# A change to a kernel

A Trainium2 kernel in raw Bass for eight cores. Each change is traced through the code before it is run; then its result is given, and at the end why.

## The inputs

From the reference program:

~~~python
kernel_name = 'mk_conv_preact_d4_conv_nchw128_921e75'
~~~

The reference program's inputs, by name, type and shape, before any split over the cores:

~~~text
x: float32 [4, 128, 128, 128]
L0_conv_ln_w: float32 [128]
L0_conv_ln_b: float32 [128]
L0_conv_W_in: float32 [512, 128]
L0_conv_conv_w: float32 [256, 4]
L0_conv_conv_b: float32 [256]
L0_conv_W_xproj: float32 [40, 256]
L0_conv_W_dt: float32 [256, 8]
L0_conv_b_dt: float32 [256]
L0_conv_A_log: float32 [256, 16]
L0_conv_D: float32 [256]
L0_conv_W_out: float32 [128, 256]
L1_conv_w_kg: float32 [36, 32, 3, 3]
L1_conv_b_kg: float32 [36]
L1_conv_w_pw: float32 [128, 32, 1, 1]
L1_conv_b_pw: float32 [128]
L2_conv_weight: float32 [8, 128, 128, 3, 3]
L2_conv_bias_e: float32 [8, 128]
L2_conv_fc_w: float32 [8, 128]
L2_conv_fc_b: float32 [8]
L2_conv_se_w1: float32 [16, 128]
L2_conv_se_w2: float32 [128, 16]
L3_conv_weight: float32 [128, 128, 3, 3]
L3_conv_conv_bias: float32 [128]
L3_conv_bias: float32 [1]
~~~

## The kernel

This version passes the check below. Parts that the changes do not touch are left out, as marked.

~~~python
from contextlib import ExitStack
import numpy as np
import concourse.bass as bass
from concourse import mybir
from concourse.bass import ds
F32 = mybir.dt.float32
F32R = mybir.dt.float32r
ALU = mybir.AluOpType
ACT = mybir.ActivationFunctionType
CORES = 8
BATCH, C, H, W = 4, 128, 128, 128
ROWS = 4
T = ROWS * W
# ... lines 14 to 16 left out
HALVES = 2
DS = 16
D_CONV = 4
QUADS = 4
STATES = 4
GROUPS = DS // STATES
UNITS = HALVES * GROUPS
NUNITS = UNITS * TILES
X_BUFS, DA_BANKS, ZS_BUFS, U_BUFS = 5, 3, 3, 2
# ... lines 26 to 28 left out
PAIRS = W // 2
# ... lines 30 to 41 left out
AT = {
    "norm_in": -12, "variance": -11, "xn": -10, "xc1": -10, "xc0": -9, "silu": -8,
    "xdbl": -7, "dt": -6, "delta": -5, "du": -4, "rep0": -4, "rep1": -2,
# ... lines 45 to 47 left out
FIRST, LAST = min(AT.values()), NUNITS - UNITS + max(AT.values())
def steps():
    return range(FIRST, LAST + 1)
def tile_at(w, stage):
    t, left = divmod(w - AT[stage], UNITS)
# ... lines 53 to 55 left out
def on_pool(q):
    return q % UNITS in (1, 3, 5)
POOLED = [sum(on_pool(j) for j in range(n)) for n in range(NUNITS + 1)]
# ... lines 59 to 62 left out
def held(q):
    return q % UNITS == UNITS - 1
def due(q):
    return q + 2 if on_pool(q) or held(q) else q + 1
def shape_tables():
# ... lines 68 to 72 left out
    for n in range(DS):
        state_sel[C_ROW + STATES * (n % STATES) + n // STATES, n] = 1.0
    sum_sel = np.kron(np.eye(C // QUADS), np.ones((STATES, 1)))
# ... lines 76 to 112 left out
def build(nc, io, out):
    ctx = ExitStack()
    with ctx:
        def sb(name, shape, dt=F32):
            return ctx.enter_context(nc.sbuf_tensor(name, shape, dt))
        def sem(name):
            return ctx.enter_context(nc.semaphore(name))
# ... lines 120 to 122 left out
        c_sel = sb("c_sel", [C, GROUPS, C])
        sum_sel = sb("sum_sel", [C, C // QUADS])
        hl = [sb(f"hl{p}", [C, T], F32R) for p in range(2)]
        w_c = sb("w_c", [C, D_CONV, HALVES * C])
# ... lines 127 to 131 left out
        a_neg = sb("a_neg", [C, UNITS * QUADS])
        state = sb("state", [C, UNITS * QUADS])
        cols = sb("cols", [C, 64])
        (ln_w, ln_b, eps_gn, b_kg, b_pw, b_e, b_l3, b_one) = (cols[:, k:k + 1] for k in range(8))
# ... lines 136 to 141 left out
        w_sum, u_bias = (cols[:, lo:lo + 8].rearrange("p (k h) -> p k h", h=HALVES) for lo in (40, 48))
# ... lines 143 to 156 left out
        def quads(n):
            return take(QUADS * n).rearrange("p (d t) -> p d t", d=QUADS)
        chain = [quads(T) for _ in range(X_BUFS)]
        delta_rep, du_rep = ([quads(T) for _ in range(HALVES)] for _ in range(2))
        b_sb = [take(T) for _ in range(GROUPS)]
        c_sb = {g: take(T) for g in (1, 3)}
        u, zs = [halves() for _ in range(U_BUFS)], [halves() for _ in range(ZS_BUFS)]
        delta, tmp = halves(), halves()
        du = tmp
        xn = take(T + D_CONV)[:, 0:T + D_CONV - 1]
        g_tile = xn[:, D_CONV - 1:]
# ... lines 168 to 170 left out
        conv_rows = arena0[:, 4 * C:4 * C + D_CONV * HALVES * C].rearrange("p (k c) -> p k c", k=D_CONV)
# ... lines 172 to 210 left out
        by_column = [v[:, 0:ROWS * PADW].rearrange("p (r w) -> p r w", r=ROWS) for v in v_parts]
        shift_rounded = v_parts[0][:, ROWS * PADW:ROWS * PADW + 3 * C].rearrange("p (k m) -> p k m", k=3)
        with nc.sbuf_tensor("over", [C, RING * TAPS * T], F32) as over:
            prods = [over[:, TAPS * T * p:TAPS * T * (p + 1)].rearrange("p (k t) -> p k t", k=TAPS) for p in range(2)]
            row_t, g_norm = ([over[:, T * (k + lo):T * (k + lo + 1)] for k in range(SPECTRUM_RING)]
                             for lo in (0, SPECTRUM_RING))
            dft_w = over[:, TAPS * T:TAPS * T + TILES * C].rearrange("p (t c) -> p t c", t=TILES)
            x_tap = prods[1]
        v_parts += [sb(f"v_part{2 + k}", [C, SIZE], F32R)[:, :] for k in range(2)]
        v_hl = [[transformed(v_parts[2 * p + k]) for k in range(2)] for p in range(2)]
        v_win = [transformed(v) for v in (sb("v_win", [C, SIZE])[:, :], dft_flat[:, 18 * C:18 * C + SIZE])]
        assert 3 * SIZE <= TAPS * T
        bank = [ctx.enter_context(nc.psum_tensor(f"bank{k}", [C, T], F32)) for k in range(8)]
        work0, work1 = bank[0], bank[1]
        da_ps, c_ps, mid_ps, y_ps = bank[0:DA_BANKS], bank[3], bank[4:6], bank[6:8]
        o_ps = bank[1:4] + bank[6:7]
        low_ps = bank[2:4]
        conv_ps = {2: ((bank[2], bank[3]), (bank[4], bank[5])), 3: ((bank[4], bank[5]), (bank[7], bank[0]))}
        names = """weights_in kernels_in late_in prep_pool prep_dve prep_pe prep_act
# ... lines 230 to 236 stand in the diff
            avg_ready se1_ps se1_ready se2_ps seexp_ready seadd_ready se_ready
            w_rounded w_split w_halved w_mixed win2 v_ready2 v_high2 v_low2 conv2_ready mid_ready2 mixed2 conv2_done x2_upd
            g3_upper g3_lower rowt_ps rowt_ready dftw_ps dftw_ready dftt_ready spec_ps
            xt_ready rot1_done o_ps o_ready ta_ready low_ps low_ready
            own_rows win3 v_ready3 v_high3 v_low3 conv3_ready mid_ready3 mixed3 conv3_done out_ready pads_done""".split()
        S = {n: sem(n) for n in names}
# ... lines 243 to 248 stand in the diff
        def tiles(tile, count=TILES):
            for i in range(count):
                tile(i, i % 2, min(i, 2), min(count - 1 - i, 2))
        loads = [
            (square[:, :], io["t_square"]), (w_in_raw, io["w_in"]), (conv_rows, io["conv_rows"].partition_broadcast(C)),
            (w_x[:, :, :], io["w_x"]), (w_dt[:, :, :], io["w_dt"]), (w_out[:, :, :], io["w_out"]),
            (a_neg[:, :], io["a_log"]), (conv_w, io["conv_w"]), (ln_w, io["ln_w"]), (ln_b, io["ln_b"]),
            (conv_b, io["conv_b"]), (dt_b, io["b_dt"]), (d_skip, io["d"]),
            (b_kg[0:36, :], io["b_kg"]), (b_kg[64:100, :], io["b_kg"]), (b_pw, io["b_pw"]),
            (b_e, io["b_e"]), (b_l3, io["b_l3"]), (b_one, io["b_one"].partition_broadcast(C)),
            (state_sel_raw, io["t_state_sel"]), (sum_sel[:, :], io["t_sum_sel"]),
        ]
        loaded = 16 * len(loads)
        late = [
            (w2, io["w2"]), (w3, io["w3"]), (se_w1, io["se_w1"]), (se_w2, io["se_w2"]),
            (tab_a, io["t_ta"]), (tab_b, io["t_tb"]), (fw, io["t_fw"]), (fh, io["t_fh"]),
            (rot, io["t_rot"].partition_broadcast(C)), (lower_half, io["lower_half"].partition_broadcast(C)),
        ]
        LATE = 16 * len(late)
# ... lines 268 to 273 stand in the diff
            sp.sem_inc(S["x1_upd"], RING)
            sp.sem_inc(S["prod1_ready"], BC_BANKS)
            for k in range(8):
                if k == 4:
                    sp.wait_ge(S["weights_in"], loaded)
                sp.dma_start(xres[:, W + 2048 * k:W + 2048 * (k + 1)],
                             io["x"][:, 2048 * k:2048 * (k + 1)]).then_inc(x_first[k], 16)
            def replicate(t, h, src, dst, signal):
# ... lines 282 to 287 stand in the diff
                    sp.dma_start(dst[s::STATES, :], part).then_inc(signal, 16)
            for w in steps():
                for g in range(GROUPS):
                    t = tile_at(w, f"b{g}")
                    if t is not None:
                        sp.wait_ge(S["dts_ready"], t + 1)
                        if t:
                            sp.wait_ge(S["drive_ready"], UNITS * (t - 1) + GROUPS + g + 1)
                        spread(b_sb[g], t, B_ROW + g, b_in[g])
                for g in c_sb:
                    t = tile_at(w, f"c{g}")
                    if t is not None:
                        sp.wait_ge(S["dts_ready"], t + 1)
                        if t:
                            sp.wait_ge(S["pprod_ready"], pooled(UNITS * (t - 1) + GROUPS + g + 1))
# ... lines 303 to 309 stand in the diff
                        replicate(t, h, delta, delta_rep, delta_in)
                        sp.wait_ge(S["du_ready"], t + 1)
                        if t:
                            sp.wait_ge(S["drive_ready"], UNITS * (t - 1) + GROUPS * (h + 1))
                        replicate(t, h, du, du_rep, du_in)
            sp.wait_ge(S["xc_ready"], HALVES * TILES)
            for dst, src in kernels:
                sp.dma_start(dst, src).then_inc(S["kernels_in"], 16)
            sp.wait_ge(S["x0_upd"], TILES)
            for dst, src in late:
                sp.dma_start(dst, src).then_inc(S["late_in"], 16)
            for i in range(TILES):
                sp.wait_ge(S["dftw_ready"], i + 1)
                sp.dma_start(dft_wt[ROWS * i:ROWS * (i + 1), :, :], dft_w[:, i, :]).then_inc(S["dftt_ready"], 16)
            def store(i, p, seen, left):
                sp.wait_ge(S["out_ready"], i + 1)
                sp.dma_start(out[:, T * i:T * (i + 1)], out_buf[p]).then_inc(stored[p], 16)
            tiles(store, OWN)
            for p in range(2):
                sp.wait_ge(stored[p], 16 * (OWN // 2))
        @block.tensor
        def _(pe):
            def mm(dst, lhs, rhs, start=True, stop=True):
                return pe.matmul(dst, lhs, rhs, start=start, stop=stop)
            pe.wait_ge(S["weights_in"], loaded)
            for k in range(4):
                last_mm = mm(bank[2][:, k:k + 1], w_in_raw[:, C * k:C * (k + 1)], ln_b)
            last_mm.then_inc(S["prep_pe"], 1)
            def group_norm(layer):
                s = layer + 1
                pe.wait_ge(S["mv_ready"], s)
                mm(work0[:, 0:1], groupmat, mv[:, 0:1]).then_inc(S["gmean_ps"], 1)
# ... lines 342 to 348 stand in the diff
                pe.wait_ge(S["dts_ready"], t + 1)
                if vectored(q):
                    pe.wait_ge(S["prod_ready"], vectored(q))
                mm(c_ps[:, :], c_sel[:, k % GROUPS, :], dts[t % 2]).then_inc(S["cbc_ready"], 1)
            def skip(t, h):
                pe.wait_ge(S["u_ready"], HALVES * (t + 1))
                if t:
                    pe.wait_ge(S["gate_done"], HALVES * (t - 1) + h + 1)
                mm(y_ps[h][:, :], w_skip[:, h, :], u[t % U_BUFS][:, h, :], stop=False).then_inc(S["skip_done"], 1)
            def sums(q):
                h, n = divmod(q % UNITS, GROUPS)
                if on_pool(q):
                    pe.wait_ge(S["pprod_ready"], pooled(q + 1))
                else:
                    pe.wait_ge(S["prod_ready"], vectored(q + 1))
                for d in range(QUADS):
                    m = mm(y_ps[h][32 * d:32 * (d + 1), :], sum_sel[:, :], chain[q % X_BUFS][:, d, :],
                           start=False, stop=(n == GROUPS - 1))
                m.then_inc(S["sums_done"], 1)
            def convolved(t, h):
                pe.wait_ge(S["xn_ready"], t + 1)
                for k in range(D_CONV):
                    m = mm(mid_ps[h][:, :], w_c[:, k, C * h:C * (h + 1)], xn[:, k:k + T],
                           start=(k == 0), stop=(k == D_CONV - 1))
                m.then_inc(S["xc_ready"], 1)
            for w in steps():
                t = tile_at(w, "silu")
                if t is not None:
                    for n, h in enumerate((1, 0)):
# ... lines 378 to 384 stand in the diff
                        sums(q)
                for h in range(HALVES):
                    t = tile_at(w, f"skip{h}")
                    if t is not None:
                        skip(t, h)
                t = tile_at(w, "project")
                if t is not None:
                    pe.wait_ge(S["gate_done"], HALVES * (t + 1))
                    pe.wait_ge(S["delta_ready"], min(t + 3, TILES))
                    mm(mid_ps[1][:, :], ident, px(t), stop=False)
                    for h in range(HALVES):
                        m = mm(mid_ps[1][:, :], w_out[:, h, :], zs[t % ZS_BUFS][:, h, :], start=False, stop=(h == 1))
                    m.then_inc(S["proj_ready"], 1)
                t = tile_at(w, "norm_in")
                if t is not None:
                    pe.wait_ge(S["g_ready"], t + 1)
                    if t:
                        pe.wait_ge(S["delta_ready"], t)
                    mm(mid_ps[0][:, :], center, g_tile).then_inc(S["cen_ready"], 1)
                t = tile_at(w, "variance")
                if t is not None:
                    pe.wait_ge(S["sq_ready"], t + 1)
                    if t >= 3:
                        pe.wait_ge(S["x0_upd"], t - 2)
                    mm(mid_ps[1][:, :], meanmat, sq).then_inc(S["var_ready"], 1)
                for h in range(HALVES):
                    t = tile_at(w, f"xc{h}")
                    if t is not None:
                        convolved(t, h)
                t = tile_at(w, "xdbl")
                if t is not None:
                    pe.wait_ge(S["zs_ready"], HALVES * t + 1)
                    for h in range(HALVES):
                        m = mm(mid_ps[1][:, :], w_x[:, h, :], u[t % U_BUFS][:, h, :], start=(h == 0), stop=(h == 1))
                    m.then_inc(S["xdbl_ready"], 1)
                t = tile_at(w, "dt")
                if t is not None:
                    pe.wait_ge(S["zs_ready"], HALVES * (t + 1))
# ... lines 423 to 428 stand in the diff
                if ky == 0:
                    pe.wait_ge(S["win1"], t + 1)
                m = mm(bank[2][:, :].rearrange("p (r w) -> p r w", r=ROWS), w_kg[:, ky, :],
                       win[t % WINS1][:, ky:ky + ROWS, 1:W + 1], start=(ky == 0), stop=(ky == 2))
                if ky == 2:
                    m.then_inc(S["bycol_ps"], 1)
            def join_columns(t, part):
                pe.wait_ge(S["byhigh_ready" if part == 0 else "bylow_ready"], t + 1)
                for kx in range(3):
                    m = mm(bank[3][:, :].rearrange("p (r w) -> p r w", r=ROWS), shift_rounded[:, kx, :],
                           by_column[part][:, :, kx:kx + W], start=(part == 0 and kx == 0), stop=(part == 1 and kx == 2))
                if part == 1:
                    m.then_inc(S["kern_ready"], 1)
            def pointwise(t, p):
                pe.wait_ge(S["x1_upd"], t + 1)
                mm(bank[p][:, :], w_pw[:, :], prods[p][:, TAPS - 1, :], stop=False)
                pe.wait_ge(S["sump_ready"], t + 1)
                mm(bank[p][:, :], w_pw[:, :], prods[p][:, 0, :], start=False).then_inc(S["pw_ready"], 1)
# ... lines 447 to 456 left out
            for part in range(2):
                join_columns(0, part)
# ... lines 459 to 483 left out
            def conv(t, p, layer, stop=True):
# ... lines 485 to 487 left out
                for c in range(len(PRODUCTS)):
                    dst = conv_ps[layer][p][c // 2][:, ROWS * PAIRS * (c % 2):ROWS * PAIRS * (c % 2 + 1)]
                    for ky in range(3):
                        for w_part, x_part in ((0, 0), (0, 1), (1, 0)):
                            m = mm(dst.rearrange("p (r j) -> p r j", r=ROWS), w_hl[w_part][:, 3 * c + ky, :],
# ... lines 493 to 549 left out
                if seen == 2:
                    conv(t, p, 3, False)
                if left:
                    low_rows(t + 1, 1 - p)
                pe.wait_ge(S["low_ready"], t + 1)
                mm(conv_ps[3][p][0][:, :], low[p], tab_b, start=False).then_inc(S["conv3_ready"], 1)
            tiles(tile3, OWN)
        @block.scalar
        def _(act):
            act.wait_ge(S["prep_pool"], 1)
            for dst, src in loads:
                act.dma_start(dst, src).then_inc(S["weights_in"], 16)
            act.preload_act_table_set(LN_EXP)
            act.wait_ge(S["weights_in"], loaded)
            act.activation(a_neg[:, :], a_neg[:, :], ACT.Exp).then_inc(S["prep_act"], 1)
            def group_norm(layer):
                s = layer + 1
                act.wait_ge(S["gvar_ps"], s)
                act.activation(glog, work1[:, 0:1], ACT.Ln, bias=eps_gn).then_inc(S["glog_ready"], 1)
# ... lines 569 to 575 stand in the diff
                act.wait_ge(S["scan_ready"], QUADS * (q + 1))
                act.activation(state[:, QUADS * k:QUADS * (k + 1)].unsqueeze(2),
                               chain[q % X_BUFS][:, :, T - 1:T], ACT.Copy).then_inc(S["st_saved"], 1)
            def decay(i):
# ... lines 580 to 592 stand in the diff
                for n, h in enumerate((1, 0)):
                    act.wait_ge(S["xc_ready"], HALVES * t + n + 1)
                    first = D_CONV - 1 if t == 0 else 0
                    for c in range(first):
                        act.activation(u[t % U_BUFS][:, h, c:c + 1], mid_ps[h][:, c:c + 1], ACT.Silu,
                                       bias=u_bias[:, c, h:h + 1])
                    act.activation(u[t % U_BUFS][:, h, first:T], mid_ps[h][:, first:T], ACT.Silu,
                                   bias=u_bias[:, D_CONV - 1, h:h + 1]).then_inc(S["u_ready"], 1)
                if t >= ZS_BUFS:
                    act.wait_ge(S["proj_ready"], t - ZS_BUFS + 1)
                for n, h in enumerate((1, 0)):
                    act.wait_ge(S["z_ready"], HALVES * t + n + 1)
                    act.activation(zs[t % ZS_BUFS][:, h, :], mid_ps[h][:, :], ACT.Silu,
                                   bias=z_bias[:, h:h + 1]).then_inc(S["zs_ready"], 1)
                act.preload_act_table_set(LN_EXP)
            def after_decay(w, n):
                t = tile_at(w, "norm_in")
                if t is not None and n == 0:
                    act.wait_ge(S["gshift_ready"], 1)
                    if t:
                        act.wait_ge(S["xn_ready"], t)
                        act.wait_ge(S["z_ready"], HALVES * t)
                        act.activation(xn[:, 0:D_CONV - 1], xn[:, T:T + D_CONV - 1], ACT.Copy).then_inc(S["hist_done"], 1)
                        act.wait_ge(S["hist_done"], t)
                    act.activation(g_tile, px(t), ACT.Identity, scale=grstd, bias=gshift).then_inc(S["g_ready"], 1)
                if t is not None and n == 3:
# ... lines 619 to 621 left out
                if t is not None and n == 1:
                    act.wait_ge(S["var_ready"], t + 1)
                    act.activation(rs, mid_ps[1][:, :], ACT.Ln, bias=eps_gn).then_inc(S["lnv_ready"], 1)
                if t is not None and n == 2:
                    act.wait_ge(S["lnv_ready"], t + 1)
                    act.activation(rs, rs, ACT.Exp, scale=-0.5).then_inc(S["rs_ready"], 1)
                t = tile_at(w, "xdbl")
                if t is not None and n == 1:
                    act.wait_ge(S["xdbl_ready"], t + 1)
                    if t >= 2:
                        act.wait_ge(S["cbc_ready"], vectored(UNITS * (t - 1)))
                        for signal in (*b_in, *c_in.values()):
                            act.wait_ge(signal, spread_done * (t - 1))
                    act.activation(dts[t % 2], mid_ps[1][:, :], ACT.Copy).then_inc(S["dts_ready"], 1)
                t = tile_at(w, "project")
                if t is not None and n == 2:
                    keep_sum(t)
                t = tile_at(w, "stats")
                if t is not None and n == 2:
                    keep_squares(t)
# ... lines 642 to 648 stand in the diff
                    act.activation(mid_ps[n][:, :], mid_ps[n][:, :], ACT.Relu,
                                   bias=dt_b[:, n:n + 1]).then_inc(S["relu_done"], 1)
                if t is not None and n == 2:
                    act.wait_ge(S["abs_done"], HALVES * (t + 1))
                    act.activation(tmp, tmp, ACT.Exp, scale=-1.0).then_inc(S["exp_done"], 1)
                if t is not None and n == 3:
                    act.wait_ge(S["exp_done"], t + 1)
                    act.activation(tmp, tmp, ACT.Ln, bias=1.0).then_inc(S["sp_ready"], 1)
            def keep_sum(t):
                act.wait_ge(S["proj_ready"], t + 1)
                act.activation(px(t), mid_ps[1][:, :], ACT.Copy,
                               accum_out=tile_sums[:, 0, t:t + 1]).then_inc(S["x0_upd"], 1)
            def keep_squares(t):
                act.wait_ge(S["x0_upd"], t + 1)
                act.wait_ge(S["neg_ready"], 1)
                act.wait_ge(S["xn_ready"], min(t + 4, TILES))
                act.activation(sq, px(t), ACT.Square, bias=neg_mean,
                               accum_out=tile_sums[:, 1, t:t + 1]).then_inc(S["stats_done"], 1)
            for w in steps():
                q = unit(w)
                if q is not None:
                    save(q)
                t = tile_at(w, "silu")
                if t is not None:
                    gates(t)
                for n in range(QUADS):
                    i = QUADS * (w + 1) + DA_BANKS + n
                    if 0 <= i < QUADS * NUNITS:
# ... lines 677 to 686 left out
            def fill_window(dst, t):
                first, last = int(t == 0), WIN_ROWS - int(t == TILES - 1)
                for r in range(WIN_ROWS):
                    if not first <= r < last:
                        act.activation(dst[:, r, 1:W + 1], ident, ACT.Copy, scale=0.0)
                return act.activation(dst[:, first:last, 1:W + 1],
# ... lines 693 to 791 left out
                    high_products(t + 2, p, 3)
            tiles(tile3, OWN)
        @block.gpsimd
        def _(pool):
            pool.memset(ones[:, :], 1.0)
            pool.memset(cols[:, :], 0.0)
            pool.memset(state[:, :], 0.0).then_inc(S["prep_pool"], 1)
            pool.wait_ge(S["weights_in"], loaded)
            for k in range(GROUPS):
                pool.tensor_copy(c_sel[:, k, :].rearrange("p (r j) -> p r j", j=STATES),
                                 state_sel_raw[:, STATES * k:STATES * (k + 1)].unsqueeze(1).broadcast_to([C, 32, STATES]))
            for h in range(HALVES):
                pool.tensor_scalar(w_skip[:, h, :], ident, d_skip[:, h:h + 1], None, ALU.mult)
            pool.tensor_scalar(w_z[:, :], w_in_raw[:, 2 * C:4 * C], ln_w, None, ALU.mult)
            pool.tensor_tensor(w_c[:, :, :], conv_rows, w_in_raw[:, 0:2 * C].unsqueeze(1).broadcast_to(
                [C, D_CONV, HALVES * C]), ALU.mult).then_inc(S["prep_pool"], 1)
            pool.wait_ge(S["prep_pool"], 2)
            pool.tensor_scalar(w_c[:, :, :], w_c[:, :, :], ln_w, None, ALU.mult).then_inc(S["prep_pool"], 1)
            for w in steps():
# ... lines 811 to 823 stand in the diff
                                       b_sb[g].unsqueeze(1).broadcast_to([C, QUADS, T]),
                                       ALU.mult).then_inc(S["drive_ready"], 1)
                q = unit(w)
                if q is not None and on_pool(q):
                    t, k = divmod(q, UNITS)
                    g = k % GROUPS
                    pool.wait_ge(c_in[g], spread_done * (t + 1))
                    pool.wait_ge(S["st_saved"], q + 1)
                    x = chain[q % X_BUFS]
                    pool.tensor_tensor(x, x, c_sb[g].unsqueeze(1).broadcast_to([C, QUADS, T]),
                                       ALU.mult).then_inc(S["pprod_ready"], 1)
            def tile1(t, p, seen, left):
                pr = prods[p]
                for half in range(2):
                    pool.wait_ge(S["prod1_ready"], TAPS * t + 4 * (half + 1) + BC_BANKS)
                    lo = 4 * half
                    pool.tensor_tensor(pr[:, lo:lo + 2, :], pr[:, lo:lo + 2, :], pr[:, lo + 2:lo + 4, :],
                                       ALU.add).then_inc(S["addp_done"], 1)
                pool.wait_ge(S["addp_done"], 3 * t + 2)
# ... lines 843 to 847 left out
            def transform(t, p, layer):
# ... lines 849 to 851 left out
                even, odd = (win[p][:, :, lo:lo + W].rearrange("p r (j c) -> p r j c", c=2)[:, :, :, 0] for lo in (2, 1))
                first, third = (win[p][:, :, lo:lo + W].rearrange("p r (j c) -> p c r j", c=2) for lo in (0, 2))
# ... lines 854 to 863 left out
            pool.wait_ge(S["late_in"], LATE)
            pool.wait_ge(S["o_ready"], 1)
            def phases(t, p):
                if t >= 2:
                    pool.wait_ge(S["low_ps"], t - 1)
                pool.tensor_tensor(ta[p], tab_a[:, ds(32 * t, 32)], ones[:, 0:1].broadcast_to([C, 32]),
                                   ALU.mult).then_inc(S["ta_ready"], 1)
            phases(0, 0)
            def tile3(t, p, seen, left):
                if left:
                    phases(t + 1, 1 - p)
                if left == 2:
                    transform(t + 2, p, 3)
            tiles(tile3, OWN)
        @block.vector
        def _(dve):
            def tile_stats(i):
                dve.bn_stats(stats[:, i, :], px(i)).then_inc(S["stats_done"], 1)
            def prepare():
# ... lines 883 to 889 stand in the diff
                dve.tensor_copy(w_sum[:, 0, :], conv_w[:, :, D_CONV - 1]).then_inc(done, 1)
                for k in range(1, D_CONV):
                    dve.wait_ge(done, k)
                    dve.tensor_tensor(w_sum[:, k, :], w_sum[:, k - 1, :], conv_w[:, :, D_CONV - 1 - k],
                                      ALU.add).then_inc(done, 1)
                dve.wait_ge(done, D_CONV)
                dve.tensor_tensor(u_bias, w_sum, x_bias.unsqueeze(1).broadcast_to([C, D_CONV, HALVES]),
                                  ALU.mult).then_inc(done, 1)
                dve.wait_ge(done, D_CONV + 1)
                dve.tensor_tensor(u_bias, u_bias, conv_b.unsqueeze(1).broadcast_to([C, D_CONV, HALVES]), ALU.add)
                dve.wait_ge(S["prep_act"], 1)
                dve.tensor_scalar(a_neg[:, :], a_neg[:, :], -1.0, None, ALU.mult).then_inc(done, 1)
# ... lines 902 to 910 stand in the diff
            def moments():
                done = S["totals_ready"]
                dve.tensor_reduce(totals, tile_sums[:, :, :], mybir.AxisListType.X, ALU.add).then_inc(done, 1)
                dve.wait_ge(done, 1)
                dve.tensor_scalar(mv, totals, 1.0 / (H * W), None, ALU.mult).then_inc(done, 1)
                dve.wait_ge(done, 2)
                dve.tensor_tensor(dmean, mv[:, 0:1], neg_mean, ALU.add).then_inc(done, 1)
                dve.wait_ge(done, 3)
                dve.tensor_scalar(neg_dmean, dmean, -1.0, None, ALU.mult).then_inc(done, 1)
                dve.wait_ge(done, 4)
                dve.scalar_tensor_tensor(out=mv[:, 1:2], in0=dmean, scalar=neg_dmean, in1=mv[:, 1:2], op0=ALU.mult,
                                         op1=ALU.add).then_inc(S["mv_ready"], 1)
            def group_norm(layer):
                s = layer + 1
                dve.wait_ge(S["stats_done"], TILES * s)
                dve.memset(spare, 0.0)
                if layer == 1:
                    moments()
# ... lines 929 to 932 left out
                dve.tensor_copy(gmean, work0[:, 0:1]).then_inc(S["gmean_ready"], 1)
                dve.wait_ge(S["gmean_ready"], 2 * s - 1)
                dve.tensor_tensor(dmean, mv[:, 0:1], gmean, ALU.subtract).then_inc(S["gmean_ready"], 1)
                dve.wait_ge(S["gmean_ready"], 2 * s)
                dve.scalar_tensor_tensor(out=gvar, in0=dmean, scalar=dmean, in1=mv[:, 1:2], op0=ALU.mult,
                                         op1=ALU.add).then_inc(S["gvar_ready"], 1)
                dve.wait_ge(S["grstd_ready"], s)
                dve.scalar_tensor_tensor(out=gshift, in0=gmean, scalar=-1.0, in1=grstd, op0=ALU.mult,
                                         op1=ALU.mult).then_inc(S["gshift_ready"], 1)
            def normalise(dst, src):
                return dve.tensor_scalar(dst, src, gmean, grstd, ALU.subtract, ALU.mult)
            def window(i, p, counter):
                normalise(win[p][:, :, 1:W + 1],
                          px(i, 6, 1).rearrange("p (r w) -> p r w", r=6)).then_inc(S[counter], 1)
            def pad_rows():
                for r in (0, H + 1):
                    dve.tensor_scalar(xres[:, W * r:W * (r + 1)], ident, 0.0, gmean, ALU.mult,
                                      ALU.add).then_inc(S["pads_done"], 1)
# ... lines 951 to 963 stand in the diff
                x = chain[q % X_BUFS][:, d, :]
                dve.tensor_tensor_scan(x, da_ps[i % DA_BANKS][:, :], x,
                                       state[:, QUADS * k + d:QUADS * k + d + 1],
                                       ALU.mult, ALU.add).then_inc(S["scan_ready"], 1)
            def read_out(q):
                dve.wait_ge(S["cbc_ready"], vectored(q + 1))
                dve.wait_ge(S["st_saved"], q + 1)
                x = chain[q % X_BUFS]
                dve.tensor_tensor(x, x, c_ps[:, :].unsqueeze(1).broadcast_to([C, QUADS, T]),
                                  ALU.mult).then_inc(S["prod_ready"], 1)
            def after_scan(w, d):
                t = tile_at(w, "xn")
                if t is not None and d == 1:
                    dve.wait_ge(S["rs_ready"], t + 1)
                    dve.wait_ge(S["cen_ready"], t + 1)
                    dve.tensor_tensor(xn[:, D_CONV - 1:], mid_ps[0][:, :], rs, ALU.mult).then_inc(S["xn_ready"], 1)
                t = tile_at(w, "delta")
# ... lines 981 to 990 stand in the diff
                    read_out(q)
                q = unit(w)
                if q is not None and not on_pool(q) and not held(q) and d == (2 if q % UNITS == 0 else 3):
                    read_out(q)
            for w in steps():
                for d in range(QUADS):
                    q = unit(w + 1)
                    if q is not None:
                        scan(q, d)
                    after_scan(w, d)
                for h in range(HALVES):
                    t = tile_at(w, f"gate{h}")
                    if t is not None:
                        dve.wait_ge(S["sums_done"], UNITS * t + GROUPS * (h + 1))
                        dve.wait_ge(S["zs_ready"], HALVES * (t + 1))
                        z = zs[t % ZS_BUFS][:, h, :]
                        dve.tensor_tensor(z, y_ps[h][:, :], z, ALU.mult).then_inc(S["gate_done"], 1)
            group_norm(1)
# ... lines 1009 to 1014 left out
            for part in range(2):
                for column in (0, W + 1):
                    dve.tensor_copy(by_column[part][:, :, column:column + 1],
                                    win[0][:, 0:ROWS, 0:1])
            dve.tensor_copy(tap_sel[:, :, :].rearrange("p k (g m) -> p k g m", g=4),
                            kernel_sel[:, :].rearrange("p (g k) -> p k g", g=4).unsqueeze(3).broadcast_to(
# ... lines 1021 to 1048 left out
            def tile1(t, p, seen, left):
                if seen == 2:
                    dve.wait_ge(S["pw_ready"], t - 1)
                for k in range(TAPS):
                    dve.wait_ge(S["bc_ready"], TAPS * t + k + 1)
                    dve.tensor_tensor(prods[p][:, k, :].rearrange("p (r w) -> p r w", r=ROWS),
                                      bank[4 + (TAPS * t + k) % BC_BANKS][:, :].rearrange("p (r w) -> p r w", r=ROWS),
                                      win[t % WINS1][:, k // 3:k // 3 + ROWS, k % 3:k % 3 + W],
                                      ALU.mult).then_inc(S["prod1_ready"], 1)
# ... lines 1058 to 1080 left out
            dve.tensor_tensor(avg, dmean, grstd, ALU.mult).then_inc(S["avg_ready"], 1)
# ... lines 1082 to 1085 left out
            def outputs(t, p, layer, bias):
                product = [b[:, lo:lo + ROWS * PAIRS] for b in conv_ps[layer][p] for lo in (0, ROWS * PAIRS)]
# ... lines 1088 to 1096 left out
            def update2(t, p):
                dve.wait_ge(S["conv2_done"], 2 * t + 2)
                dve.wait_ge(S["win2"], min(t + 2, TILES))
                dve.scalar_tensor_tensor(out=px(t), in0=gated[p], scalar=se, in1=px(t), op0=ALU.mult,
# ... lines 1101 to 1131 left out
            def take_half(lo, hi):
                own = OWN * T
                dve.copy_predicated(xres[:, lo:hi], lower_half.bitcast(mybir.dt.int32).broadcast_to([C, hi - lo]),
                                    xres[:, own + lo:own + hi]).then_inc(S["own_rows"], 1)
# ... lines 1136 to 1157 left out
            def rotate(dst, src, axis, k):
                cos, sin = (rot[:, T * (2 * axis + a):T * (2 * axis + a + 1)] for a in range(2))
                x4, s4, r4 = (v.rearrange("p (y r x) -> p y r x", y=MODES, r=2) for v in (src, sin, rot_tmp))
                for r in range(2):
                    dve.tensor_tensor(r4[:, :, r, :], x4[:, :, 1 - r, :], s4[:, :, r, :], ALU.mult)
                dve.tensor_tensor(dst, src, cos, ALU.mult).then_inc(S["rot1_done"], 1)
                dve.wait_ge(S["rot1_done"], k)
                dve.tensor_tensor(dst, dst, rot_tmp, ALU.add).then_inc(S["xt_ready"], 1)
# ... lines 1166 to 1187 left out
def kernel(**inputs):
# ... lines 1189 to 1197 left out
    a_log = x["L0_conv_A_log"].reshape(HALVES, QUADS, 32, GROUPS, STATES).transpose(2, 4, 0, 3, 1).reshape(C, -1)
    dt_cols, bc_cols = x["L0_conv_W_xproj"].T[:, 0:8], x["L0_conv_W_xproj"].T[:, 8:40]
    b_cols, c_cols = (v.reshape(HALVES * C, GROUPS, STATES).transpose(0, 2, 1).reshape(HALVES * C, DS)
# ... lines 1201 to 1211 left out
    arrays = {
        "w_in": x["L0_conv_W_in"].T, "w_x": halves(w_x),
        "w_dt": np.pad(x["L0_conv_W_dt"].T.reshape(8, HALVES, C), ((0, C - 8), (0, 0), (0, 0))), "w_out": halves(x["L0_conv_W_out"].T),
        "a_log": a_log, "conv_w": halves(x["L0_conv_conv_w"]), "conv_rows": x["L0_conv_conv_w"].T.reshape(1, D_CONV, -1),
# ... lines 1216 to 1243 left out
    done = run_bass_kernel_spmd(nc, in_maps, core_ids=list(range(CORES)))
    y = np.empty((BATCH, C, SPLIT, OWN * T), np.float32)
    for core in range(CORES):
        image, half = divmod(core, SPLIT)
        y[image, :, half] = done.results[core]["out"]
    return y.reshape(BATCH, C, H, W)
~~~

## The check

Each version is built for the chip and then run in the instruction-level simulator with its race detector on. The run must end, and the outputs must be finite and agree with the reference within bounds. A version can fail by a data race, a semaphore race, a deadlock, NaN or inf, wrong values, a read of memory that it has not written, or a refusal by the build. The simulator fills memory that was never written with NaN and refuses most reads of bytes that still belong to an earlier tile.

## Change 1, to the kernel above

~~~diff
--- before.py
+++ after.py
@@ -230,7 +230,7 @@
             stats_done neg_ready totals_ready mv_ready gmean_ps gmean_ready gvar_ready gvar_ps glog_ready grstd_ready
             gshift_ready g_ready cen_ready sq_ready var_ready lnv_ready rs_ready hist_done xn_ready
             xc_ready z_ready u_ready zs_ready xdbl_ready dts_ready dt_ready abs_done relu_done exp_done
-            sp_ready delta_ready du_ready skip_done cbc_ready drive_ready da_ready
+            sp_ready delta0_ready du0_ready drive0_ready delta_ready du_ready skip_done cbc_ready drive_ready da_ready
             scan_ready st_saved prod_ready pprod_ready sums_done gate_done proj_ready x0_upd
             selectors win1 bycol_ps byhigh_ready bylow_ready kern_ready kh_ready kl_ready bc_ready prod1_ready addp_done
             sump_ready pw_ready x1_upd
@@ -243,6 +243,7 @@
         x_first = [sem(f"x_first{k}") for k in range(8)]
         delta_in, du_in = ([sem(f"{n}_in{h}") for h in range(HALVES)] for n in ("delta", "du"))
         b_in, c_in = [sem(f"b_in{g}") for g in range(GROUPS)], {g: sem(f"c_in{g}") for g in c_sb}
+        delta_first, du_first = ([sem(f"{n}_first{d}") for d in range(QUADS)] for n in ("delta", "du"))
         stored = [sem(f"stored{p}") for p in range(2)]
         def px(i, rows=ROWS, up=0):
             return xres[:, ds(W * (1 - up) + T * i, rows * W)]
@@ -268,6 +269,8 @@
         kernels = [(kernel_sel, io["t_kernel_sel"]), (w_kg, io["w_kg"]), (shift_sel, io["t_shift_sel"]), (w_pw, io["w_pw"])]
         KERNELS_IN = 16 * len(kernels)
         rep_done, spread_done = 16 * QUADS, 16 * STATES
+        def replicated(h, n):
+            return rep_done * (n - 1 if h == 0 else n)
         block = ctx.enter_context(nc.Block())
         @block.sync
         def _(sp):
@@ -282,6 +285,13 @@
                 for d in range(QUADS):
                     part = src[32 * d:32 * (d + 1), h, :].unsqueeze(1).broadcast_to([32, STATES, T])
                     sp.dma_start(dst[h][:, d, :], part).then_inc(signal[h], 16)
+            def replicate_first():
+                for d in range(QUADS):
+                    for src, dst, ready, signal in ((delta, delta_rep, "delta0_ready", delta_first),
+                                                    (du, du_rep, "du0_ready", du_first)):
+                        sp.wait_ge(S[ready], 1)
+                        part = src[32 * d:32 * (d + 1), 0, :].unsqueeze(1).broadcast_to([32, STATES, T])
+                        sp.dma_start(dst[0][:, d, :], part).then_inc(signal[d], 16)
             def spread(dst, t, row, signal):
                 for s in range(STATES):
                     part = dts[t % 2][row + STATES * s:row + STATES * s + 1, :].unsqueeze(1).broadcast_to([1, 32, T])
@@ -303,7 +313,9 @@
                         spread(c_sb[g], t, C_ROW + g, c_in[g])
                 for h in range(HALVES):
                     t = tile_at(w, f"rep{h}")
-                    if t is not None:
+                    if t == 0 and h == 0:
+                        replicate_first()
+                    elif t is not None:
                         sp.wait_ge(S["delta_ready"], t + 1)
                         if t:
                             sp.wait_ge(S["da_ready"], QUADS * (UNITS * (t - 1) + GROUPS * (h + 1)))
@@ -342,7 +354,6 @@
                 pe.wait_ge(S["gvar_ready"], s)
                 mm(work1[:, 0:1], groupmat, gvar).then_inc(S["gvar_ps"], 1)
             group_norm(0)
-            pe.wait_ge(S["prep_dve"], D_CONV + 2)
             pe.wait_ge(S["prep_pool"], 3)
             def bcast_c(q):
                 t, k = divmod(q, UNITS)
@@ -378,7 +389,7 @@
                         pe.wait_ge(S["u_ready"], HALVES * t + n + 1)
                         mm(mid_ps[h][:, :], w_z[:, C * h:C * (h + 1)], xn[:, D_CONV - 1:]).then_inc(S["z_ready"], 1)
                 q = unit(w)
-                if q is not None and not on_pool(q):
+                if q and not on_pool(q):
                     bcast_c(q)
                 for q in (w - 2, w - 1):
                     if unit(q) is not None and due(q) == w:
@@ -423,6 +434,8 @@
                     pe.wait_ge(S["dts_ready"], t + 1)
                     for h in range(HALVES):
                         mm(mid_ps[h][:, :], w_dt[:, h, :], dts[t % 2]).then_inc(S["dt_ready"], 1)
+                if w == AT["delta"]:
+                    bcast_c(0)
             pe.wait_ge(S["kernels_in"], KERNELS_IN)
             group_norm(1)
             def by_columns(t, ky):
@@ -569,7 +582,6 @@
                 act.wait_ge(S["glog_ready"], s)
                 act.activation(grstd, glog, ACT.Exp, scale=-0.5).then_inc(S["grstd_ready"], 1)
             group_norm(0)
-            act.wait_ge(S["prep_dve"], D_CONV + 2)
             act.wait_ge(S["prep_pool"], 3)
             def save(q):
                 k = q % UNITS
@@ -580,13 +592,18 @@
                 q, d = divmod(i, QUADS)
                 t, k = divmod(q, UNITS)
                 h = k // GROUPS
-                act.wait_ge(delta_in[h], rep_done * (t + 1))
+                if i < QUADS:
+                    act.wait_ge(delta_first[d], 16)
+                else:
+                    act.wait_ge(delta_in[h], replicated(h, t + 1))
                 if i >= DA_BANKS:
                     act.wait_ge(S["scan_ready"], i - DA_BANKS + 1)
                 act.activation(da_ps[i % DA_BANKS][:, :], delta_rep[h][:, d, :], ACT.Exp,
                                scale=a_neg[:, QUADS * k + d:QUADS * k + d + 1]).then_inc(S["da_ready"], 1)
             def gates(t):
                 act.preload_act_table_set(SILU)
+                if t == 0:
+                    act.wait_ge(S["prep_dve"], D_CONV + 2)
                 if t >= U_BUFS:
                     act.wait_ge(S["skip_done"], HALVES * (t - U_BUFS + 1))
                     act.wait_ge(S["du_ready"], t - U_BUFS + 1)
@@ -642,7 +659,10 @@
                 t = tile_at(w, "dt")
                 if t is not None and n < HALVES:
                     if t:
-                        act.wait_ge(du_in[n], rep_done * t)
+                        act.wait_ge(du_in[n], replicated(n, t))
+                    if t == 1 and n == 0:
+                        for d in range(QUADS):
+                            act.wait_ge(du_first[d], 16)
                     act.wait_ge(S["dt_ready"], HALVES * t + n + 1)
                     act.activation(tmp[:, n, :], mid_ps[n][:, :], ACT.Abs, bias=dt_b[:, n:n + 1]).then_inc(S["abs_done"], 1)
                     act.wait_ge(S["abs_done"], HALVES * t + n + 1)
@@ -811,13 +831,18 @@
                 t = tile_at(w, "du")
                 if t is not None:
                     pool.wait_ge(S["delta_ready"], t + 1)
-                    pool.tensor_tensor(du, delta, u[t % U_BUFS], ALU.mult).then_inc(S["du_ready"], 1)
+                    lo = int(t == 0)
+                    pool.tensor_tensor(du[:, lo:HALVES, :], delta[:, lo:HALVES, :], u[t % U_BUFS][:, lo:HALVES, :],
+                                       ALU.mult).then_inc(S["du_ready"], 1)
                 q = unit(w + 2)
-                if q is not None:
+                if q:
                     t, k = divmod(q, UNITS)
                     h, g = divmod(k, GROUPS)
                     pool.wait_ge(b_in[g], spread_done * (t + 1))
-                    pool.wait_ge(du_in[h], rep_done * (t + 1))
+                    pool.wait_ge(du_in[h], replicated(h, t + 1))
+                    if q == 1:
+                        for d in range(QUADS):
+                            pool.wait_ge(du_first[d], 16)
                     if q >= X_BUFS:
                         pool.wait_ge(S["sums_done"], q - X_BUFS + 1)
                     pool.tensor_tensor(chain[q % X_BUFS], du_rep[h],
@@ -883,7 +908,6 @@
                 done = S["prep_dve"]
                 dve.wait_ge(S["weights_in"], loaded)
                 dve.wait_ge(S["prep_pe"], 1)
-                dve.memset(eps_gn, 1e-5)
                 dve.tensor_copy(x_bias, bank[2][:, 0:2])
                 dve.tensor_copy(z_bias, bank[2][:, 2:4])
                 dve.tensor_tensor(b_l3, b_l3, b_one, ALU.add)
@@ -902,9 +926,9 @@
                 dve.wait_ge(done, D_CONV + 2)
                 dve.wait_ge(S["prep_pool"], 3)
                 dve.memset(xn[:, 0:D_CONV - 1], 0.0)
+            dve.wait_ge(S["weights_in"], loaded)
+            dve.memset(eps_gn, 1e-5)
             for k in range(8):
-                if k == 6:
-                    prepare()
                 dve.wait_ge(x_first[k], 16)
                 for j in range(4):
                     tile_stats(4 * k + j)
@@ -951,13 +975,18 @@
                 dve.wait_ge(S["pads_done"], WINS1 + 2)
             group_norm(0)
             dve.tensor_scalar(neg_mean, gmean, -1.0, None, ALU.mult).then_inc(S["neg_ready"], 1)
-            done = S["prep_dve"]
-            dve.wait_ge(S["prep_pe"], 1)
+            prepare()
             def scan(q, d):
                 k = q % UNITS
                 i = QUADS * q + d
+                if q == 0:
+                    dve.wait_ge(b_in[0], spread_done)
+                    dve.wait_ge(du_first[d], 16)
+                    dve.tensor_tensor(chain[0][:, d, :], du_rep[0][:, d, :], b_sb[0], ALU.mult).then_inc(
+                        S["drive_ready" if d == QUADS - 1 else "drive0_ready"], 1)
+                    dve.wait_ge(S["drive0_ready"], min(d + 1, QUADS - 1))
                 dve.wait_ge(S["da_ready"], i + 1)
-                if d == 0:
+                if d == (QUADS - 1 if q == 0 else 0):
                     dve.wait_ge(S["drive_ready"], q + 1)
                     if q >= UNITS:
                         dve.wait_ge(S["st_saved"], q - UNITS + 1)
@@ -981,10 +1010,17 @@
                 if t is not None and d == 1:
                     dve.wait_ge(S["relu_done"], HALVES * (t + 1))
                     dve.wait_ge(S["sp_ready"], t + 1)
+                    if t == 1:
+                        for n in range(QUADS):
+                            dve.wait_ge(delta_first[n], 16)
                     for h in range(HALVES):
                         if t:
-                            dve.wait_ge(delta_in[h], rep_done * t)
+                            dve.wait_ge(delta_in[h], replicated(h, t))
                         a = dve.tensor_tensor(delta[:, h, :], mid_ps[h][:, :], tmp[:, h, :], ALU.add)
+                        if t == 0 and h == 0:
+                            a.then_inc(S["delta0_ready"], 1)
+                            dve.wait_ge(S["delta0_ready"], 1)
+                            dve.tensor_tensor(du[:, 0, :], delta[:, 0, :], u[0][:, 0, :], ALU.mult).then_inc(S["du0_ready"], 1)
                     a.then_inc(S["delta_ready"], 1)
                 q = unit(w - 1)
                 if q is not None and held(q) and d == 0:
~~~

### Trace

1. Hunks in order.
- Names: adds `delta0_ready`, `du0_ready`, `drive0_ready`.
- Adds `delta_first[d]` and `du_first[d]`, eight DMA semaphores.
- `replicated(h, n)`: 64(n-1) for h=0, 64n for h=1.
- SP: `replicate_first` makes eight DMAs into `delta_rep[0]` and `du_rep[0]` and replaces rep0 of tile 0.
- PE: drops the `prep_dve` wait; `bcast_c(0)` (bank 3) moves to the end of w=-5.
- ACT: the `prep_dve` wait moves into `gates(0)`; `decay` and the dt stage get new waits.
- Pool: du of tile 0 covers only half 1; unit 0 is no longer driven; new waits.
- DVE: `eps_gn` memset goes early; `prepare()` moves after `group_norm(0)`; unit 0 is driven quad by quad in `scan`; `du[:, 0, :]` of tile 0 is made in the delta stage.

2. Semaphore space: the printed names add up to 114, with 8 `x_first`, 4 `delta_in`/`du_in`, 4 `b_in`, 2 `c_in`, 8 new and 2 `stored`, so 142 of the 256 on the core, of which some are reserved. This fits.

3. Does anything need `prepare()` earlier? `eps_gn` is a column of `cols`, which Pool clears before `prep_pool` 1. ACT's loads follow that, and DVE waits `weights_in`, so the memset follows the clear. ACT reads `eps_gn` after `gvar_ps`, which depends on the later DVE increment of `gvar_ready`. `prepare` needs `prep_pe` 1, `prep_act` 1 and `prep_pool` 3. PE and ACT give theirs before their `group_norm(0)`, and Pool needs only loads. No cycle.

4. Removed waits. PE's printed weights `w_c`, `w_z`, `w_skip` and `c_sel` come from Pool under `prep_pool` 3; `w_x`, `w_dt`, `w_out` and `sum_sel` are loads. ACT reads `u_bias` and `z_bias` in `gates(0)` behind `prep_dve` 6. The printed increments are 1+3+1+1 = 6. `a_neg` is read in `decay`, later on ACT. Bank 2 holds the bias products that DVE copies; ACT overwrites it at `decay(2)`, behind `delta_first[2]`, whose DMA waits `delta0_ready`, given by DVE after `prepare`. The memset of `xn[:, 0:3]` precedes DVE's `xn_ready`, which PE waits for.

5. `bcast_c(0)` at w=-5: `dts_ready` 1 comes from ACT in w=-7; `vectored(0)` is 0, so there is no prod wait. It increments `cbc_ready` once, and `if q and ...` skips 0 in the old place. Unit 2 still waits for one read-out. Closed.

6. Half 0 of tile 0. DVE writes `delta[:, 0, :]`, increments and waits `delta0_ready` 1, then writes `du[:, 0, :]`, which is `tmp[:, 0, :]`. The wait covers both the read of delta and the earlier read of tmp. `u[0]` was written by ACT before `sp_ready` 1. Pool writes only `du[:, 1:2, :]` after `delta_ready` 1, which only h=1 gives, after the tmp half 1 read. Shapes are [128, 1, 512] on all three operands. Good.

7. Reuse in tile 1. ACT's Abs on `tmp[:, 0, :]` waits `du_in[0]` ≥ 0 and all four `du_first` at 16; n=1 waits `du_in[1]` ≥ 64. DVE's delta waits all `delta_first`, then `delta_in[1]` ≥ 64. For t=2, h=0 both need 64, the count after tile 1. For t=31, 64·30. The DMAs of tile 0 h=0 never touch `delta_in[0]`, so the counts agree. A wait for 0 is met at once.

8. `decay`: i=0..3 wait `delta_first[0..3]` in turn; i=4..15 wait for 0 after ACT has seen all four. i=32 (t=1) waits `replicated(0, 2)` = 64. Closed.

9. Does the first scan have its drive? At w=-1, `scan(0, d)` multiplies `du_rep[0][:, d, :]` by `b_sb[0]` into `chain[0][:, d, :]`. For d=0,1,2 it increments `drive0_ready` and waits 1, 2, 3. Only DVE increments that semaphore, so those read-after-writes are closed. For d=3 the increment goes to `drive_ready`; the `drive0_ready` wait is 3 again and does not cover this write. The cover should be `dve.wait_ge(S["drive_ready"], q + 1)`, that is ≥ 1.

10. Who else increments `drive_ready`? Pool, for units 1, 2, and so on. Formerly Pool did unit 0 too, so value 1 meant unit 0. Now Pool's first is q=1 in its own w=-1. Its waits are `b_in[1]` ≥ 64, `du_in[0]` ≥ 0, and `du_first[0..3]` ≥ 16; `q >= X_BUFS` is false. None depends on DVE's drive of quad 3. DVE reaches quad 3 only after three multiplies and three scans, the latter bound to `da_ready`. So Pool's increment may come before or after DVE's, with nothing between them.

11. Result: DVE's wait for `drive_ready` ≥ 1 can be met by Pool's unit 1 while the multiply into `chain[0][:, 3, :]` is in flight. The scan then reads those bytes on the same engine; by the Trainium skill's page on VectorE, the DRAIN does not make a same-engine read-after-write safe, so the semaphore is needed. Pool can even give q=1..4 without DVE, since the first `sums_done` wait is at q=5.

12. Other waits on `drive_ready`. `scan(1, 0)` waits 2, behind DVE's own increment, but Pool's q=1 and q=2 could supply 2 without it. SP's du rep0 for t=1 waits 4, reachable by Pool alone, yet SP first waits `da_ready` ≥ 16, which needs `scan_ready` 13 and so unit 0 scanned. `b_sb[0]` for t=1 waits 5; Pool's fifth is q=5, behind `sums_done` 1, so unit 0 is finished. Those close.

13. Weighing: no deadlock, since each new wait has an independent producer. The fault is the shared `drive_ready`: two unordered increments from DVE and Pool, with a wait at 1 that either can meet. It holds in the program's ordering whatever the timing, so a race detector should name it as a semaphore race. The consequent read of `chain[0][:, 3, :]` before its write is confirmed is the secondary form, a data race. The forecast is a failure by semaphore race in the first unit.

Verdict before the run: it fails with a semaphore race (chance of passing: 8 in 100).

### Result

The version failed with a semaphore race.

~~~text
SemaphoreRace: DVE (I-16709) waits for semaphore $144 drive_ready >= 1, which can be met by Pool (I-14713) (incremented it to 1) and also by DVE (I-16705) (incremented it to 4): on hardware the wait may pass after either.
~~~

## Trying a fix

Steps 10 and 11 found this fault: DVE I-16709 is the wait for `drive_ready` >= 1, Pool I-14713 unit 1's drive, DVE I-16705 quad 3's. Quad 3 needs `drive0_ready`; SP can pre-count unit 0, but must then wait 4 before refilling `b_sb[0]`.

~~~diff
--- before.py
+++ after.py
@@ -277,4 +277,5 @@
             sp.sem_inc(S["x1_upd"], RING)
             sp.sem_inc(S["prod1_ready"], BC_BANKS)
+            sp.sem_inc(S["drive_ready"], 1)
             for k in range(8):
                 if k == 4:
@@ -304,4 +305,6 @@
                         if t:
                             sp.wait_ge(S["drive_ready"], UNITS * (t - 1) + GROUPS + g + 1)
+                        if t == 1:
+                            sp.wait_ge(S["drive0_ready"], QUADS)
                         spread(b_sb[g], t, B_ROW + g, b_in[g])
                 for g in c_sb:
@@ -984,8 +987,8 @@
                     dve.wait_ge(du_first[d], 16)
                     dve.tensor_tensor(chain[0][:, d, :], du_rep[0][:, d, :], b_sb[0], ALU.mult).then_inc(
-                        S["drive_ready" if d == QUADS - 1 else "drive0_ready"], 1)
-                    dve.wait_ge(S["drive0_ready"], min(d + 1, QUADS - 1))
+                        S["drive0_ready"], 1)
+                    dve.wait_ge(S["drive0_ready"], d + 1)
                 dve.wait_ge(S["da_ready"], i + 1)
-                if d == (QUADS - 1 if q == 0 else 0):
+                if q and d == 0:
                     dve.wait_ge(S["drive_ready"], q + 1)
                     if q >= UNITS:
~~~

Only DVE now raises `drive0_ready`, to 4, so each quad waits for its own multiply. SP's increment of `drive_ready` precedes its DMAs that fill `b_sb[1]`, which Pool's unit 1 awaits, so the order is fixed and every later threshold keeps its meaning. The new SP wait orders the `b_sb[0]` refill after all four DVE reads and closes no cycle with tile 0. The remaining risk is a fault in the left-out lines, or one the first stop hid. Chance of passing: 77 in 100.

The patched version passed the check.

The run confirms for the simulator that unit 0's drive is closed; the patched version was not run on a chip. It cures the fault and gives up no overlap. The cause's "must then wait 4 before refilling `b_sb[0]`" is false: the refill needs Pool's unit 4, driven after Pool saw `st_saved` ≥ 2, so after all four DVE reads. The forecast credits that redundant SP wait too; no run tested the patch without it. Its "every later threshold keeps its meaning" is too wide: SP's wait for `drive_ready` ≥ 4 before refilling `du_rep[0]` no longer covers unit 0's multiplies. SP's earlier wait for `da_ready` ≥ 16, which needs unit 0 scanned, covers them.

## Why change 1 failed

A wait for a count may be met by any engine's increments, so an increment that it does not count but that can help to reach the threshold must be ordered after the wait or after the increments that it counts. The wait for 1 counts DVE's quad 3, and Pool's unit 1 is ordered after neither; the message reports that either increment can meet the wait. Before the change Pool alone raised `drive_ready`, in unit order, so 1 always meant unit 0.

In the patched version SP and Pool both raise it, but SP's increment comes before the DMAs of `b_in[1]` that Pool's unit 1 waits for. The count for unit 0 now says nothing of DVE's multiplies; `drive0_ready` does.

A chip is exposed too. After Pool's increment nothing holds the scan until the multiply has landed, and the VectorE page of the Trainium skill says the DRAIN does not make a same-engine read-after-write safe. Actual corruption there is not run.

The trace in hindsight. Steps 9 to 11 decided it: the wait for 1, the missing cover at quad 3, and Pool's rival increment.

Step 11 is false in "Pool can even give q=1..4 without DVE". Pool drives unit 3 at w=1, then in the same pass waits `st_saved` ≥ 2 to read out unit 1, which needs DVE's scans. Unit 4 comes at w=2, so Pool alone gives three, which fits the message's "to 4".

Step 12 is false in "waits 4, reachable by Pool alone", for the same reason: Pool alone reaches 3. Its conclusion that the reuse closes stands, and that same `st_saved` wait also orders the refill of `b_sb[0]`.

The semaphore total of 142 and the prepare sum of 6 recount correctly. The passing run settles for the simulator the moved `prepare()` and the tile 1 reuse waits. The read of quad 3 before its write is confirmed, step 13's secondary form, is closed in the patched version by `drive0_ready` ≥ 4; no run reported it on its own.

To carry over. When part of one engine's work moves to another engine but keeps the same semaphore, check each wait on it for whether increments that it does not count, ordered neither after the wait nor after the counted ones, can help to reach the threshold. If they can, order them, or give the moved work a count of its own and recheck what each old threshold still covers.
